# A change to a kernel

A Trainium2 kernel in raw Bass. Each change is traced through the code before it is run; then its result is given, and at the end why.

## The inputs

The reference program's inputs, by name, type and shape:

~~~text
x: float32 [64, 64, 256]
ctx_2048: float32 [64, 64, 256]
mask_1xSxS2_ff0: float32 [1, 64, 64]
L0_attn_W_in: float32 [256, 1288]
L0_attn_conv_w: float32 [768, 4]
L0_attn_conv_b: float32 [768]
L0_attn_dt_bias: float32 [8]
L0_attn_A_log: float32 [8]
L0_attn_D_param: float32 [8]
L0_attn_norm_w: float32 [512]
L0_attn_W_out: float32 [512, 256]
L0_xattn_Wq: float32 [256, 2048]
L0_xattn_bq: float32 [2048]
L0_xattn_Wk: float32 [256, 512]
L0_xattn_bk: float32 [512]
L0_xattn_Wv: float32 [256, 512]
L0_xattn_bv: float32 [512]
L0_xattn_Wo: float32 [2048, 256]
L0_xattn_qn_w: float32 [128]
L0_xattn_kn_w: float32 [128]
L0_ffn_w_gate: float32 [1024, 256]
L0_ffn_w_up: float32 [1024, 256]
L0_ffn_w_down: float32 [256, 1024]
L0_ffn_ln_weight: float32 [1024]
~~~

## The kernel

This version passes the check below. Parts that the changes do not touch are left out, as marked.

~~~python
from contextlib import ExitStack
import numpy as np
import concourse.bass as bass
# ... lines 4 to 9 stand in the diff
AX = mybir.AxisListType
P = 128
SEQ = 64
D = 256
DC = D // P
PKW = 32
NG = P // PKW
DI = 512
# ... lines 18 to 20 left out
XCH = DI // P
TAPS = 4
LN_EPS = 1e-5
NH, NKV, HD = 16, 4, 128
# ... lines 25 to 35 left out
        self.sem, self.rate, self.k = sem, rate, k
def after(eng, step, tiles):
    if not isinstance(tiles, int) or tiles > 0:
        eng.wait_ge(step.sem, tiles * step.rate - (step.rate - step.k - 1))
def count(eng, step, value):
    if not isinstance(value, int) or value > 0:
        eng.wait_ge(step.sem, value)
def bcast(ap, shape):
    return ap.to_broadcast(shape)
def decoder_layer(nc, x, ctx_2048, mask, W_in, conv_w, conv_b, dt_bias, A_log, D_param, norm_w, W_out,
                  Wq, bq, Wk, bk, Wv, bv, Wo, qn_w, kn_w, w_gate, w_up, w_down, ln_weight, out):
    B = x.shape[0]
    TILES = B * SEQ // P
# ... lines 49 to 51 left out
    with ExitStack() as ctx:
# ... lines 53 to 56 left out
        ident = sb("ident", [P, P])
# ... lines 58 to 95 left out
        m_xn = sb("m_xn", [P, D])
        m_xnT = sb("m_xnT", [P, DC, P])
# ... lines 98 to 112 left out
        m_sq = sb("m_sq", [P, XCH, P])
        ssy = sb("ssy", [P, 3])
        c_in = sb("c_in", [P, D])
# ... lines 116 to 120 left out
        x_xn = sb("x_xn", [P, D])
        xcT = sb("xcT", [P, 2 * DC, P])
        c_hi = sb("c_hi", [P, DC, P], F32R)
        c_lo = sb("c_lo", [P, DC, P], F32R)
        kb = sb("kb", [P, NKV, HD])
        ksq = sb("ksq", [P, NKV, HD])
        kss = sb("kss", [P, 3, NKV])
        kT = sb("kT", [P, NKV, P])
        vb = sb("vb", [P, NKV * HD])
        qT = sb("qT", [P, 2, NH, SEQ])
        q2 = sb("q2", [P, 2, NH, SEQ])
# ... lines 132 to 142 left out
        o_f = [ksq[:].rearrange("p a b -> p (a b)").rearrange("p (h l) -> p h l", h=8),
               th[:, 0:XCH, :].rearrange("p a b -> p (a b)").rearrange("p (h l) -> p h l", h=8)]
        wo_stage = stage[:, 1, :].rearrange("p (h n) -> p h n", h=NH // 2)
        wk = pT[:].rearrange("p j n -> p (j n)").rearrange("p (c n) -> p c n", c=DC)
        x_f = sb("x_f", [P, D])
        x3 = sb("x3", [P, D])
        f_st = sb("f_st", [P, 6])
        f_mv = sb("f_mv", [P, 4])
        f_xn = sb("f_xn", [P, D])
        f_qb = sb("f_qb", [P, D], BF16)
# ... lines 153 to 161 left out
        w_abs = q2[:].rearrange("p a h s -> p (a h s)")
        h_q = sb("h_q", [P, 2 * FF], BF16)
# ... lines 164 to 169 stand in the diff
          w_bc_l w_in_l w_conv w_rate w_bq w_qk w_skip w_out_l w_small w_q_l w_attn w_o_l w_kv w_gate_l w_up_l w_down_l
          c_memset c_ident c_select c_later c_consts c_round p_exp p_scaled p_wout p_qk p_hi p_lo p_ohi p_olo
          q_sum q_tot q_mean q_step q_bf q_t q_evac
# ... lines 173 to 179 stand in the diff
          x_sum0+x_inv0+x_sum1+x_inv1 x_p0+x_p1 x_PT0+x_PT1 x_pT0+x_pT1 x_O0+x_O1
          x_oh00+x_of00+x_oh11+x_oh01+x_of11+x_oh10 x_ol00+x_ol11 x_ol01+x_ol10 x_out x_x2
          f_copy f_stats+f_mean f_veps+f_rstd f_xn f_am+f_am2+f_r+f_s f_q1+f_q2 f_T f_qTc
# ... lines 183 to 202 left out
        x_Obank = [[X2, X1], [X0, F1]]
        x_Qbank = [X0, X1, X2, X0]
        last_G, last_U = [M0, M1], {TILES - 2: [F0, M2], TILES - 1: [X2, X0]}
# ... lines 206 to 208 left out
        def is_last(t):
            return isinstance(t, int) and t == TILES - 1
        def up_banks(t, n):
            if isinstance(t, int) and t >= TILES - 2:
                return last_G[n], last_U[t][n]
            return F1, F0
        def turn_bank(t):
            return M2 if isinstance(t, int) and t >= TILES - 2 else F0
        def tiles(i):
            return [i + 2 - k if 0 <= i + 2 - k < TILES else None for k in range(7)]
        @block.sync
        def _(sp):
# ... lines 221 to 226 left out
            def load_x(t):
                after(sp, s["m_xn"], t)
                sp.sem_inc(s["sp_waited"].sem, 1)
                count(sp, s["x_loaded"], t * 16)
                sp.sem_inc(s["sp_waited"].sem, 1)
                sp.dma_start(x_in[:], x_t[t]).then_inc(s["x_loaded"].sem, 16)
            def load_xm(t):
                after(sp, s["m_x1"], t)
                sp.sem_inc(s["sp_waited"].sem, 1)
                count(sp, s["xm_loaded"], t * 16)
# ... lines 237 to 243 stand in the diff
                sp.dma_start(c_in[:], ctx_t[t]).then_inc(s["c_loaded"].sem, 16)
            def store(t):
                after(sp, s["f_x3"], t + 1)
                sp.sem_inc(s["sp_waited"].sem, 1)
# ... lines 248 to 253 stand in the diff
                after(sp, s["f_out"], t)
                sp.sem_inc(s["sp_waited"].sem, 1)
                count(sp, s["f_hT"], t * 16)
                sp.sem_inc(s["sp_waited"].sem, 1)
                sp.dma_start_transpose(h_qT, h_qb).then_inc(s["f_hT"].sem, 16)
            def body(i):
                if not isinstance(i, int) or i + 2 < TILES:
                    load_x(i + 2)
                if not isinstance(i, int) or i < TILES:
                    load_xm(i)
                if not isinstance(i, int) or 0 < i < TILES:
# ... lines 265 to 270 stand in the diff
                sp.dma_start(w_stage[n].rearrange("p (j n) -> p j n", n=cols), w.rearrange("(j p) n -> p j n", p=P)
                             ).then_inc((s["w_gate_l"], s["w_up_l"], s["w_down_l"])[n].sem, 16)
            load_stage(0, w_gate, D)
            load_x(1)
            load_stage(1, w_up, D)
            sp.dma_start(w_out[:], W_out.rearrange("(j p) n -> p j n", p=P)).then_inc(s["w_out_l"].sem, 16)
            load_stage(2, w_down, FF)
            sp.dma_start(c_in[:], ctx_t[0]).then_inc(s["c_loaded"].sem, 16)
# ... lines 279 to 281 left out
            body(0)
# ... lines 283 to 287 left out
            sp.dma_start(bk_r[:], row(bk, NKV * HD)).then_inc(s["w_attn"].sem, 16)
            sp.dma_start(bv_r[:], row(bv, NKV * HD)).then_inc(s["w_attn"].sem, 16)
# ... lines 290 to 292 left out
            body(1)
            sp.wait_ge(s["p_olo"].sem, NH // 2)
            sp.dma_start(wo_stage, wo_rows[:, NH // 2:, :]).then_inc(s["w_o_l"].sem, 16)
            for i in range(2, 5):
                body(i)
            with sp.Fori(5, TILES - 2) as i:
                body(i)
            for i in range(TILES - 2, TILES + 4):
                body(i)
            sp.wait_ge(s["out_stored"].sem, 16 * TILES)
        @block.gpsimd
        def _(pool):
            g = nc.gpsimd
            g.memset(ident[:], 0.0).then_inc(s["c_memset"].sem, 1)
# ... lines 307 to 319 left out
            g.tensor_copy(identb[:], ident[:]).then_inc(s["c_ident"].sem, 1)
# ... lines 321 to 324 left out
            def ready(step, tiles):
                after(pool, step, tiles)
                pool.sem_inc(s["g_waited"].sem, 1)
# ... lines 328 to 334 left out
            def m_dt_log(t):
# ... lines 336 to 350 left out
                count(pool, s["m_log"], t * LOG + 8)
                g.tensor_tensor(lo, lo, r2, ALU.mult).then_inc(s["m_log"].sem, 1)
                count(pool, s["m_log"], t * LOG + 9)
                g.tensor_tensor(lo, lo, r2, ALU.add).then_inc(s["m_log"].sem, 1)
                count(pool, s["m_log"], t * LOG + 10)
# ... lines 356 to 364 left out
            def m_decay_in(t):
                after(pool, s["m_dAl"], t + 1)
                after(pool, s["m_seg"], t)
                g.tensor_tensor(seg_hi[:], bcast(causal[:, :].unsqueeze(1), [P, NHM, SEQ]),
                                bcast(dtA_hi[:].bitcast(F32).unsqueeze(2), [P, NHM, SEQ]), ALU.mult).then_inc(s["m_Rh"].sem, 1)
                g.tensor_tensor(seg_lo[:], bcast(causal[:, :].unsqueeze(1), [P, NHM, SEQ]),
                                bcast(dtA_lo[:].unsqueeze(2), [P, NHM, SEQ]), ALU.mult).then_inc(s["m_Rl"].sem, 1)
            def m_skip(t):
                after(pool, s["m_xs"], t + 1)
                after(pool, s["m_y"], t)
                g.tensor_tensor(xd[:], xc[:, 0:XCH, :], bcast(d_ch[:, :].unsqueeze(2), [P, XCH, P]),
                                ALU.mult).then_inc(s["m_xd"].sem, 1)
            def m_rms(t):
                ready(s["m_ssy"], t + 1)
                g.tensor_scalar(ssy[:, 1:2], ssy[:, 0:1], 1.0 / DI, 4.0 * LN_EPS, ALU.mult, ALU.add).then_inc(s["m_v4"].sem, 1)
                after(pool, s["m_v4"], t + 1)
                g.tensor_tensor(ssy[:, 2:3], ssy[:, 1:2], minus_half[:, 0:1], ALU.pow).then_inc(s["m_ry"].sem, 1)
            def x_norm(t):
                inv_sqrt(t, s["x_mean"], s["x_veps"], s["x_rstd"], x_mv, LN_EPS)
            def x_khat(t):
                ready(s["x_ksq"], t + 1)
# ... lines 386 to 399 stand in the diff
                g.tensor_tensor(c_lo[:], xcT[:, DC:, :], c_hi[:].bitcast(F32), ALU.subtract).then_inc(s["x_clo"].sem, 1)
            def x_mask(t, n):
                after(pool, x_s1[1], t + 1)
                g.tensor_tensor(pr_half[n], pr_half[n], bcast(mask2[:, :].unsqueeze(1), [P, NPAIR, SEQ]),
                                ALU.add).then_inc(x_s2[n].sem, 1)
            def x_sub(t, n):
                after(pool, x_mx[n], t + 1)
                g.tensor_tensor(pr_half[n], pr_half[n], bcast(mx[:, n, 0, :].unsqueeze(2), [P, NPAIR, SEQ]),
                                ALU.subtract).then_inc(x_s4[n].sem, 1)
            def x_prob(t, n):
                after(pool, x_inv[n], t + 1)
                g.tensor_tensor(pr_half[n], pr_half[n], bcast(mx[:, n, 2, :].unsqueeze(2), [P, NPAIR, SEQ]),
# ... lines 412 to 422 left out
            def w_qk_scale():
# ... lines 424 to 426 left out
                g.tensor_scalar(qk_w[:, 2:3], qk_w[:, 2:3], float(HD) ** -0.5, None, ALU.mult).then_inc(s["p_qk"].sem, 1)
# ... lines 428 to 432 left out
            def w_out_scale():
                pool.wait_ge(s["w_out_l"].sem, 16)
                g.tensor_tensor(w_out[:], w_out[:], bcast(nw[:, :].unsqueeze(2), [P, XCH, D]), ALU.mult).then_inc(s["p_wout"].sem, 1)
# ... lines 436 to 527 left out
            def body(ms, mn, m, xa, xb, f, fb, extra=None):
                if xb is not None:
                    x_mask(xb, 0)
                    x_mask(xb, 1)
                if f is not None:
                    f_norm(f)
                if xb is not None:
                    x_sub(xb, 0)
                    x_sub(xb, 1)
                if m is not None:
                    m_decay_in(m)
                if xb is not None:
                    x_prob(xb, 0)
                    x_prob(xb, 1)
                if ms is not None:
                    m_norm(ms)
                if m is not None:
                    m_skip(m)
                if xa is not None:
                    x_split(xa)
                if f is not None:
                    f_scales(f)
                if xb is not None:
                    x_o_low(xb, 0)
                    x_o_low(xb, 1)
                if xa is not None:
                    x_rms(xa)
                if m is not None:
                    m_rms(m)
                if xa is not None:
                    x_khat(xa)
                if f is not None:
                    f_rms(f)
                if m is not None:
                    x_norm(m)
                if mn is not None:
                    m_dt_log(mn)
# ... lines 565 to 577 left out
        def _(act):
            sc = nc.scalar
# ... lines 580 to 585 left out
            for u in range(2):
                act.dma_start(d_ch[u * HP:(u + 1) * HP, :],
                              D_param.rearrange("(j u) -> u j", u=2)[u:u + 1].to_broadcast([HP, XCH]),
                              allow_slow_non_contiguous=True).then_inc(s["w_skip"].sem, 16)
            act.dma_start(nw[:], norm_w.rearrange("(j p) -> p j", p=P), allow_slow_non_contiguous=True).then_inc(s["w_skip"].sem, 16)
            def w_sum(n):
                act.wait_ge((s["w_gate_l"], s["w_up_l"], s["w_down_l"])[n].sem, 16)
                count(act, s["q_sum"], n)
                sc.activation(w_abs, w_stage[n], ACT.Abs, accum_out=wsum[:, n:n + 1]).then_inc(s["q_sum"].sem, 1)
            def w_ternary(n):
                act.wait_ge(s["q_step"].sem, 2 * n + 2)
                sc.activation(w_tern[n], w_stage[n], ACT.Identity, bias=round_c[:, 0:1]).then_inc(s["q_bf"].sem, 1)
            def w_turned(n):
                for half in range(2):
                    act.wait_ge(s["q_t"].sem, 2 * n + half + 1)
                    w = (wgT, wuT, wdT)[n][:].rearrange("p a b -> p (a b)")
                    sc.copy(w[:, half * 1024:(half + 1) * 1024], (F0, F1)[half][:, :].bitcast(BF16)).then_inc(s["q_evac"].sem, 1)
            def x_hold(t):
                after(act, s["m_x1"], t + 1)
                after(act, s["x_copy"], t)
                sc.copy(x_k[:], x1[:]).then_inc(s["x_hold"].sem, 1)
            def x_keep(t):
                after(act, s["x_hold"], t + 1)
                after(act, s["x_x2"], t)
                sc.copy(x_x[:], x_k[:]).then_inc(s["x_copy"].sem, 1)
            def f_keep(t):
                after(act, s["x_x2"], t + 1)
                after(act, s["f_x3"], t)
                sc.copy(x_f[:], x2[:]).then_inc(s["f_copy"].sem, 1)
# ... lines 615 to 620 stand in the diff
            def m_tap_bc(t):
                after(act, s["m_X2"], t + 1)
                after(act, s["m_raw"], t + 1)
                after(act, s["m_G"], t)
                for j in range(XCH, NCH):
                    last = sc.activation(xc[:, j, :], M0[:, (j - XCH) * P:(j - XCH + 1) * P], ACT.Identity,
                                         bias=cb[:, j:j + 1], scale=cw[:, j, TAPS - 1:TAPS])
                last.then_inc(s["m_tapb"].sem, 1)
            def m_tap_x(t):
                after(act, s["m_X1"], t + 1)
                after(act, s["m_y"], t)
                for j in range(XCH):
                    last = sc.activation(xc[:, j, :], M2[:, j * P:(j + 1) * P], ACT.Identity,
                                         bias=cb[:, j:j + 1], scale=cw[:, j, TAPS - 1:TAPS])
                last.then_inc(s["m_tapa"].sem, 1)
            def m_tanh_z(t):
                after(act, s["m_Z"], t + 1)
                after(act, s["m_yf"], t)
                sc.activation(zs[:], M1[:, :].rearrange("p (j n) -> p j n", j=XCH), ACT.Tanh, scale=0.5).then_inc(s["m_tz"].sem, 1)
            def m_tanh_bc(t):
                after(act, s["m_convb"], t + 1)
                sc.activation(th[:, XCH:NCH, :], xc[:, XCH:NCH, :], ACT.Tanh).then_inc(s["m_tb"].sem, 1)
            def m_tanh_x(t):
                after(act, s["m_conva"], t + 1)
                sc.activation(th[:, 0:XCH, :], xc[:, 0:XCH, :], ACT.Tanh).then_inc(s["m_ta"].sem, 1)
            def m_decay(t):
                after(act, s["m_seg"], t + 1)
                after(act, s["m_Ma"], t)
                sc.activation(decay[:], M1[:, :].rearrange("p (h l) -> p h l", h=NHM), ACT.Exp).then_inc(s["m_E"].sem, 1)
            def m_square(t):
                after(act, s["m_yf"], t + 1)
                after(act, s["m_ssy"], t)
# ... lines 653 to 659 stand in the diff
                    after(act, x_ol[0][0], xb + 1)
# ... lines 661 to 666 stand in the diff
                              scale=qk_w[:, 2:3]).then_inc(s["x_kT"].sem, 1)
            def x_q_bias(t, g):
                after(act, x_Q[g], t + 1)
                for n in range(4):
                    last = sc.activation(qT[:, :, 4 * g + n, :], x_Qbank[g][:, n * P:(n + 1) * P].rearrange("p (a n) -> p a n", a=2),
                                         ACT.Identity, bias=bqT[:, 4 * g + n:4 * g + n + 1])
                last.then_inc(x_qb[g].sem, 1)
            def x_q_square(t, g):
# ... lines 675 to 677 left out
                sc.activation(q2[:, :, 4 * g:4 * g + 4, :], qT[:, :, 4 * g:4 * g + 4, :], ACT.Square).then_inc(x_q2[g].sem, 1)
            def x_sums_copy(xa, m):
                after(act, s["x_ss"], (m if xa is None else xa + 1) + 1)
                sc.copy(ssr[:], M2[:, 0:2 * P]).then_inc(s["x_ssc"].sem, 1)
            def x_exp(t, n):
                after(act, x_s4[n], t + 1)
                sc.activation(pr_half[n], pr_half[n], ACT.Exp).then_inc(x_ex[n].sem, 1)
            def x_pT_copy(t, n):
                after(act, x_PT[n], t + 1)
                sc.copy(pT[:, 4 * n:4 * n + 4, :],
                        x_PTbank[n][:, :].rearrange("p (c n) -> p c n", c=4)).then_inc(x_pT[n].sem, 1)
            def x_o_high(t, n, a):
# ... lines 690 to 692 left out
                sc.copy(o_hi[:, 8 * n:8 * n + 8, a, :],
                        x_Obank[n][a][:, :].rearrange("p (h l) -> p h l", h=8)).then_inc(x_oh[n][a].sem, 1)
            def x_o_copy(t, n):
                sc.copy(o_f[n], x_Obank[n][n][:, :].rearrange("p (h l) -> p h l", h=8)).then_inc(x_of[n].sem, 1)
            def w_o_high(n):
                act.wait_ge(s["w_o_l"].sem, 16 * n + 16)
                sc.copy(wo_hi[:, 8 * n:8 * n + 8, :], wo_stage).then_inc(s["p_ohi"].sem, 1)
            def f_T_copy(t):
                after(act, s["f_T"], t + 1)
                sc.copy(f_qT[:], turn_bank(t)[:, 0:P].bitcast(BF16).rearrange("p (c n) -> p c n", c=DC)).then_inc(s["f_qTc"].sem, 1)
            def f_tanh(t, n):
# ... lines 704 to 707 left out
                sc.activation(h[:, n * 512:(n + 1) * 512], up_banks(t, n)[0][:, :], ACT.Tanh,
                              scale=f_sc[:, 5:6]).then_inc((s["f_t0"], s["f_t1"])[n].sem, 1)
# ... lines 710 to 713 left out
            def a_exp():
                act.wait_ge(s["w_rate"].sem, 16 * W_RATE)
                sc.activation(a_neg[:], a_neg[:], ACT.Exp).then_inc(s["p_exp"].sem, 1)
                act.wait_ge(s["p_scaled"].sem, 2)
            def w_kv_high():
                act.wait_ge(s["w_kv"].sem, 32)
                sc.copy(wk_hi[:], wk).then_inc(s["p_hi"].sem, 1)
                sc.copy(wv_hi[:], wv).then_inc(s["p_hi"].sem, 1)
            def f_square(t):
                after(act, s["f_h1"], t + 1)
                after(act, s["f_css"], t)
                sc.activation(h_sq, h, ACT.Square, accum_out=f_sc[:, 4:5]).then_inc(s["f_ss"].sem, 1)
            def fill():
# ... lines 727 to 737 left out
                m_xnT_copy(1)
# ... lines 739 to 759 left out
                m_xnT_copy(2)
                x_q_square(0, 2)
                x_q_square(0, 3)
                m_square(1)
                x_sums_copy(0, 1)
# ... lines 765 to 770 stand in the diff
                m_tanh_bc(2)
                m_tanh_z(2)
# ... lines 773 to 793 left out
                m_xnT_copy(3)
# ... lines 795 to 801 left out
                x_o_high(0, 1, 0)
                x_sums_copy(1, 2)
# ... lines 804 to 812 stand in the diff
            def tail(f, fm, x):
                x_exp(x, 0)
                x_exp(x, 1)
                f_T_copy(fm)
                f_tanh(fm, 0)
                x_pT_copy(x, 0)
                x_pT_copy(x, 1)
                f_tanh(fm, 1)
# ... lines 821 to 826 left out
                f_square(fm)
                f_keep(fm)
# ... lines 829 to 834 left out
            def body(ms, mn, m, xa, xb, f, fb, extra=None):
                if xa is not None:
# ... lines 837 to 842 stand in the diff
                    w_turned(2)
                if xb is not None:
# ... lines 845 to 859 left out
                    x_pT_copy(xb, 1)
                if xa is not None:
# ... lines 862 to 869 stand in the diff
                    x_o_high(xb, 0, 1)
                if f is not None:
# ... lines 872 to 889 left out
                if mn is not None:
                    m_dt_exp(mn)
                if f is not None:
                    f_square(f)
# ... lines 894 to 903 stand in the diff
            act.wait_ge(s["c_round"].sem, 1)
            fill()
            body(*tiles(3), extra=3)
            body(*tiles(4))
            with act.Fori(5, TILES - 2) as i:
                body(i + 2, i + 1, i, i - 1, i - 2, i - 3, i - 4)
            for i in range(TILES - 2, TILES + 1):
                body(*tiles(i))
            tail(TILES - 3, TILES - 2, TILES - 1)
        @block.vector
        def _(dve):
            v = nc.vector
            def statistics(t, src, st, mv, stats, mean):
                v.bn_stats(st[:], src).then_inc(stats.sem, 1)
                after(dve, stats, t + 1)
                dve.sem_inc(s["v_waited"].sem, 1)
# ... lines 920 to 923 left out
            def m_spread(t):
                count(dve, s["x_loaded"], t * 16 + 16)
                v.bn_stats(m_st[:], x_in[:]).then_inc(s["m_stats"].sem, 1)
            def m_average(t):
                after(dve, s["m_stats"], t + 1)
# ... lines 929 to 935 stand in the diff
                v.tensor_tensor(dts[:, 0, :], M0[:, 2 * P:2 * P + NHM], dtb[:], ALU.add).then_inc(s["m_raw"].sem, 1)
                after(dve, s["m_raw"], t + 1)
# ... lines 938 to 947 left out
            def conv(t, bank, lo, hi, ready, done, base):
                after(dve, ready, t + 1)
                for back in range(1, TAPS):
                    if back > 1:
                        count(dve, s["m_tap"], t * 4 + base + back - 1)
# ... lines 953 to 958 left out
            def m_conv_bc(t):
                conv(t, M0, XCH, NCH, s["m_tapb"], s["m_convb"], 0)
            def m_conv_x(t):
                conv(t, M2, 0, XCH, s["m_tapa"], s["m_conva"], 2)
            def m_silu_bc(t):
                after(dve, s["m_tb"], t + 1)
                v.scalar_tensor_tensor(out=xc[:, XCH:NCH, :], in0=th[:, XCH:NCH, :], scalar=1.0,
                                       in1=xc[:, XCH:NCH, :], op0=ALU.add, op1=ALU.mult).then_inc(s["m_bc"].sem, 1)
            def m_silu_x(t):
                after(dve, s["m_ta"], t + 1)
                v.scalar_tensor_tensor(out=xc[:, 0:XCH, :], in0=th[:, 0:XCH, :], scalar=1.0,
                                       in1=xc[:, 0:XCH, :], op0=ALU.add, op1=ALU.mult).then_inc(s["m_xs"].sem, 1)
# ... lines 971 to 977 left out
            def m_mix(t):
# ... lines 979 to 981 left out
                v.tensor_tensor(mw[:], decay[:], bcast(gm[:, :].unsqueeze(1), [P, NHM, SEQ]), ALU.mult).then_inc(s["m_Ma"].sem, 1)
# ... lines 983 to 987 left out
            def m_skip(t):
# ... lines 989 to 995 left out
                last.then_inc(s["m_y"].sem, 1)
            def m_gate(t):
                after(dve, s["m_y"], t + 1)
                v.tensor_tensor(yT[:], yT[:], zs[:], ALU.mult).then_inc(s["m_yf"].sem, 1)
            def m_total(t):
                after(dve, s["x_ssT"], t + 1)
                v.tensor_reduce(ssy[:, 0:1], M2[:, 2 * P:3 * P].rearrange("p (g r) -> p g r", g=NG)[:, :, 2],
                                AX.X, ALU.add).then_inc(s["m_ssy"].sem, 1)
            def m_residual(t):
# ... lines 1005 to 1008 left out
                v.scalar_tensor_tensor(out=x1[:], in0=M2[:, 0:D], scalar=ssy[:, 2:3], in1=x_m[:],
                                       op0=ALU.mult, op1=ALU.add).then_inc(s["m_x1"].sem, 1)
# ... lines 1011 to 1016 left out
            def x_kv(t):
                after(dve, s["x_K"], t + 1)
                v.tensor_tensor(kb[:].rearrange("p a b -> p (a b)"), X2[:, :], bk_r[:], ALU.add).then_inc(s["x_kb"].sem, 1)
# ... lines 1020 to 1033 left out
            def x_q_mean(t):
                after(dve, s["x_ssT"], t + 2)
                v.tensor_scalar(rq[:, 0, :].rearrange("p (a r g) -> p a r g", a=2, r=2),
                                M2[:, 2 * P:4 * P].rearrange("p (a g r) -> p a r g", a=2, g=NG)[:, :, 0:2, :],
                                1.0 / HD, RMS_EPS, ALU.mult, ALU.add).then_inc(s["x_qv"].sem, 1)
            def x_scale(t, a):
                after(dve, x_S[a], t + 1)
                after(dve, s["x_rq"], t + 1)
                v.tensor_tensor(pr[:, :, a, :], (X0, X1)[a][:, :].rearrange("p (j e) -> p j e", j=NPAIR),
                                bcast(rq[:, 1, a * NPAIR:(a + 1) * NPAIR].unsqueeze(2), [P, NPAIR, SEQ]),
                                ALU.mult).then_inc(x_s1[a].sem, 1)
# ... lines 1045 to 1052 left out
            def x_residual(t):
# ... lines 1054 to 1056 left out
                v.tensor_tensor(x2[:], X1[:, 0:D], x_x[:], ALU.add).then_inc(s["x_x2"].sem, 1)
            def f_stats(t):
                after(dve, s["x_x2"], t + 1)
                statistics(t, x2[:], f_st, f_mv, s["f_stats"], s["f_mean"])
# ... lines 1061 to 1119 left out
            def w_means():
                dve.wait_ge(s["q_tot"].sem, 1)
                v.tensor_scalar(wmean[:], F0[:, 0:3], 1.0 / (D * FF), QUANT_EPS, ALU.mult, ALU.max).then_inc(s["q_mean"].sem, 1)
# ... lines 1123 to 1129 left out
            def fill():
# ... lines 1131 to 1187 left out
                x_scale(0, 0)
                x_scale(0, 1)
# ... lines 1190 to 1216 left out
                m_conv_bc(3)
                w_round(2)
# ... lines 1219 to 1226 stand in the diff
                f_range(fm)
                x_max(x, 0)
                x_max(x, 1)
                f_quant(fm)
# ... lines 1231 to 1233 left out
                f_gate(fm, 0)
                f_value(fm, 0)
                x_o_low(x, 0, 1)
                x_o_low(x, 1, 0)
                f_gate(fm, 1)
                f_value(fm, 1)
                f_weight(fm)
                f_residual(f)
                f_highest(fm)
                f_hquant(fm)
                x_residual(x)
                f_stats(x)
# ... lines 1246 to 1248 left out
                f_residual(fm)
# ... lines 1250 to 1253 left out
                f_weight(x)
                f_highest(x)
# ... lines 1256 to 1265 stand in the diff
                if xb is not None:
                    x_max(xb, 1)
# ... lines 1268 to 1276 left out
                if ms is not None:
                    m_average(ms)
# ... lines 1279 to 1289 left out
                if ms is not None:
                    m_norm(ms)
# ... lines 1292 to 1309 left out
                if mn is not None:
                    m_dt(mn)
                if m is not None:
                    m_total(m)
                if mn is not None:
                    m_dt_ratio(mn)
# ... lines 1316 to 1324 left out
                if mn is not None:
                    m_silu_z(mn)
                    m_conv_bc(mn)
# ... lines 1328 to 1330 left out
                    x_residual(xb)
                if mn is not None:
# ... lines 1333 to 1340 stand in the diff
            v.tensor_copy(causal[SEQ:P, :], upper[SEQ:P, SEQ:P]).then_inc(s["c_select"].sem, 1)
            dve.wait_ge(s["c_select"].sem, 5)
            v.tensor_copy(later_r[:], later[:]).then_inc(s["c_later"].sem, 1)
            m_spread(0)
            m_average(0)
            m_norm(0)
# ... lines 1347 to 1358 stand in the diff
            mm = nc.tensor.matmul
            def split_product(out, left, right, first, last):
# ... lines 1361 to 1363 left out
            def m_transpose(t):
                after(pe, s["m_xn"], t + 1)
                after(pe, s["m_Gm"], t)
                for c in range(DC):
                    last = nc.tensor.transpose(M0[:, c * P:(c + 1) * P], m_xn[:, c * P:(c + 1) * P], ident[:])
                last.then_inc(s["m_T"].sem, 1)
            def m_project_bc(t):
                after(pe, s["m_xnT"], t + 1)
                after(pe, s["m_y"], t)
                for j in range(XCH, NCH):
                    for c in range(DC):
                        mm(M0[:, (j - XCH) * P:(j - XCH + 1) * P], w_in[:, c, DI + j * P:DI + (j + 1) * P],
                           m_xnT[:, c, :], start=(c == 0), stop=(c == DC - 1))
                for c in range(DC):
                    last = mm(M0[:, 2 * P:2 * P + NHM], m_xnT[:, c, :], w_in[:, c, DI + NCH * P:],
                              start=(c == 0), stop=(c == DC - 1))
                last.then_inc(s["m_X2"].sem, 1)
            def m_project_x(t):
                after(pe, s["m_x1"], t)
                for j in range(XCH):
                    for c in range(DC):
                        last = mm(M2[:, j * P:(j + 1) * P], w_in[:, c, DI + j * P:DI + (j + 1) * P],
                                  m_xnT[:, c, :], start=(c == 0), stop=(c == DC - 1))
                last.then_inc(s["m_X1"].sem, 1)
            def m_project_z(t):
                after(pe, s["m_E"], t)
                after(pe, s["m_xnT"], t + 1)
                for j in range(XCH):
# ... lines 1392 to 1400 left out
            def m_scores(t):
                after(pe, s["m_bc"], t + 1)
                for a in range(2):
                    half = slice(a * SEQ, (a + 1) * SEQ)
                    last = mm(M0[half, 320:320 + SEQ], xc[:, XCH, half], xc[:, XCH + 1, half], start=True, stop=True)
                last.then_inc(s["m_G"].sem, 1)
            def m_x_turn(t):
                after(pe, s["m_xs"], t + 1)
                for j in range(XCH):
                    last = nc.tensor.transpose(M2[:, j * P:(j + 1) * P], xc[:, j, :], ident[:])
                last.then_inc(s["m_Xtr"].sem, 1)
            def m_mix(t, mn):
                if mn is not None:
                    after(pe, s["m_xnT"], mn + 1)
                after(pe, s["m_Ma"], t + 1)
                after(pe, s["m_Xdt"], t + 1)
                pe.sem_inc(s["p_waited"].sem, 1)
                for j in range(XCH):
# ... lines 1419 to 1423 left out
                last.then_inc(s["m_Y"].sem, 1)
            def m_output(t, xa):
                if xa is not None:
                    after(pe, s["x_qv"], xa + 1)
                after(pe, s["m_ssy"], t + 1)
                after(pe, s["m_yf"], t + 1)
                for j in range(XCH):
                    last = mm(M2[:, 0:D], yT[:, j, :], w_out[:, j, :], start=(j == 0), stop=(j == XCH - 1))
# ... lines 1432 to 1443 stand in the diff
                    after(pe, s["x_scaled0"], t)
                    after(pe, s["x_TT"], t + 1)
# ... lines 1446 to 1449 left out
                for n in range(4 * g, 4 * g + 4):
                    for c in range(DC):
                        last = mm(x_Qbank[g][:, (n % 4) * P:(n % 4 + 1) * P], wq[:, c, n * HD:(n + 1) * HD],
                                  xcT[:, c, :], start=(c == 0), stop=(c == DC - 1))
                last.then_inc(x_Q[g].sem, 1)
            def x_sums(xa, m):
                if m is not None:
                    after(pe, s["m_y"], m + 1)
                if xa is not None:
                    after(pe, x_q2[3], xa + 1)
                    for r in range(2):
                        for g in range(NG):
                            j = r * NG + g
                            last = mm(M2[g * PKW:(g + 1) * PKW, 0:2 * P], pick[:, r, :],
                                      q2[:, :, 2 * j:2 * j + 2, :].rearrange("p a h s -> p a (h s)"),
                                      start=(r == 0), stop=(r == 1 and m is None))
                if m is not None:
                    after(pe, s["m_sq"], m + 1)
                    for g in range(NG):
                        last = mm(M2[g * PKW:(g + 1) * PKW, 0:P], pick[:, 2, :], m_sq[:, g, :], start=xa is None, stop=True)
                last.then_inc(s["x_ss"].sem, 1)
            def x_sums_turn(xa, m):
                after(pe, s["x_ssc"], (m if xa is None else xa + 1) + 1)
                pe.sem_inc(s["p_waited"].sem, 1)
                for a in range(2 if xa is not None else 1):
                    last = nc.tensor.transpose(M2[:, 2 * P + a * P:2 * P + (a + 1) * P],
                                               ssr[:, a * P:(a + 1) * P], ident[:])
# ... lines 1477 to 1658 left out
            def tail(f, fm, x):
# ... lines 1660 to 1673 left out
                f_down(fm)
                f_transpose(x)
                after(pe, s["f_h1"], fm + 1)
# ... lines 1677 to 1680 left out
            def body(ms, mn, m, xa, xb, f, fb, extra=None):
# ... lines 1682 to 1704 left out
                    x_p_turn(xb, 1, xa)
                if m is not None:
# ... lines 1707 to 1714 stand in the diff
                    m_mix(m, mn)
                if f is not None:
# ... lines 1717 to 1727 left out
                if mn is not None:
                    m_project_bc(mn)
# ... lines 1730 to 1733 left out
                if mn is not None:
                    m_project_z(mn)
# ... lines 1736 to 1745 left out
            body(*tiles(3), extra=3)
            body(*tiles(4))
            with pe.Fori(5, TILES - 2) as i:
# ... lines 1749 to 1770 left out
~~~

## The check

Each version is built for the chip and then run in the instruction-level simulator with its race detector on. The run must end, and the outputs must be finite and agree with the reference within bounds. A version can fail by a data race, a semaphore race, a deadlock, NaN or inf, wrong values, a read of memory that it has not written, or a refusal by the build. The simulator fills memory that was never written with NaN and refuses most reads of bytes that still belong to an earlier tile.

## Change 1, to the kernel above

~~~diff
--- before.py
+++ after.py
@@ -4,6 +4,7 @@
 from concourse import mybir
 F32 = mybir.dt.float32
 BF16 = mybir.dt.bfloat16
+U16 = mybir.dt.uint16
 F32R = mybir.dt.float32r
 ACT = mybir.ActivationFunctionType
 ALU = mybir.AluOpType
@@ -164,6 +165,12 @@
         w_tern = [h_q[:]] * 3
         h_qb = h_q[:, 0:FF]
         h_qT = h_q[:, FF:2 * FF].rearrange("p (c n) -> p c n", c=FC)
+        m_halves = m_sq[:, 0:XCH // 2, :].rearrange("p a b -> p (a b)").bitcast(U16)
+        m_halvesT = m_sq[:, XCH // 2:, :].rearrange("p a b -> p (a b)").bitcast(U16).rearrange("p (g n) -> p g n", g=2 * DC)
+        c_flat = q2[:].rearrange("p a h s -> p (a h s)")
+        c_halves = c_flat[:, 0:D].bitcast(U16)
+        c_halvesT = c_flat[:, D:2 * D].bitcast(U16).rearrange("p (g n) -> p g n", g=2 * DC)
+        M_TURN, C_TURN = 4, 2
         bank = [ctx.enter_context(nc.psum_tensor(f"bank{n}", [P, 512], F32)) for n in range(8)]
         M0, M1, M2, X0, X1, X2, F0, F1 = bank
         names = """p_waited v_waited g_waited sp_waited a_waited x_loaded c_loaded out_stored
@@ -173,7 +180,7 @@
           xm_loaded m_stats+m_mean m_veps+m_rstd m_xn m_T m_xnT m_X2+m_Z+m_X1 m_tapb+m_tapa
           m_raw+m_rl+m_nabs m_u m_up+m_rec+m_ratio m_log m_dt+m_dtA m_dAh+m_dAl m_Rh+m_Rl m_seg m_E m_tz m_zs
           m_tap m_convb+m_conva m_tb+m_ta m_bc+m_xs m_G m_Gm+m_Ma m_Xtr m_Xdt m_xd
-          m_Y m_y+m_yf m_sq m_ssy m_v4+m_ry m_out m_x1
+          m_Y m_y+m_yf m_sq m_ssy m_v4+m_ry m_out m_x1 m_planes m_turned c_planes c_turned c_xT
           x_hold x_copy x_stats+x_mean x_veps+x_rstd x_xn x_T x_TT x_K+x_V x_kb+x_vb x_ksq x_kv+x_rk+x_kh
           x_chi+x_clo x_KT x_kT x_Q0+x_Q1+x_Q2+x_Q3 x_qb1 x_qb0+x_qb2+x_qb3 x_sq0+x_sq1+x_sq2+x_sq3 x_ss x_ssc x_ssT x_qv x_rq
           x_S0+x_S1 x_scaled0+x_scaled1 x_masked0+x_masked1 x_mx0+x_mx1 x_less0+x_less1 x_ex0+x_ex1
@@ -237,7 +244,10 @@
                 sp.sem_inc(s["sp_waited"].sem, 1)
                 sp.dma_start(x_m[:], x_t[t]).then_inc(s["xm_loaded"].sem, 16)
             def load_ctx(t):
-                after(sp, s["x_T"], t)
+                if isinstance(t, int) and t <= C_TURN:
+                    after(sp, s["x_T"], t)
+                else:
+                    count(sp, s["c_planes"], t - C_TURN)
                 sp.sem_inc(s["sp_waited"].sem, 1)
                 count(sp, s["c_loaded"], t * 16)
                 sp.sem_inc(s["sp_waited"].sem, 1)
@@ -248,6 +258,18 @@
                 count(sp, s["out_stored"], t * 16)
                 sp.sem_inc(s["sp_waited"].sem, 1)
                 sp.dma_start(out_t[t], x3[:]).then_inc(s["out_stored"].sem, 16)
+            def turn_m(t):
+                count(sp, s["m_planes"], t - M_TURN + 1)
+                sp.sem_inc(s["sp_waited"].sem, 1)
+                count(sp, s["m_turned"], (t - M_TURN) * 16)
+                sp.sem_inc(s["sp_waited"].sem, 1)
+                sp.dma_start_transpose(m_halvesT, m_halves).then_inc(s["m_turned"].sem, 16)
+            def turn_c(t):
+                count(sp, s["c_planes"], t - C_TURN + 1)
+                sp.sem_inc(s["sp_waited"].sem, 1)
+                count(sp, s["c_turned"], (t - C_TURN) * 16)
+                sp.sem_inc(s["sp_waited"].sem, 1)
+                sp.dma_start_transpose(c_halvesT, c_halves).then_inc(s["c_turned"].sem, 16)
             def turn_h(t):
                 after(sp, s["f_hq2"], t + 1)
                 sp.sem_inc(s["sp_waited"].sem, 1)
@@ -265,6 +287,10 @@
                     load_ctx(i)
                 if not isinstance(i, int) or i > 3:
                     store(i - 4)
+                if not isinstance(i, int) or M_TURN <= i + 2 < TILES:
+                    turn_m(i + 2)
+                if not isinstance(i, int) or C_TURN <= i < TILES:
+                    turn_c(i)
                 if not isinstance(i, int) or 2 < i < TILES + 2:
                     turn_h(i - 3)
             def load_stage(n, w, cols):
@@ -386,14 +412,13 @@
                 g.tensor_scalar(kss[:, 1, :], kss[:, 0, :], 1.0 / HD, RMS_EPS, ALU.mult, ALU.add).then_inc(s["x_kv"].sem, 1)
                 after(pool, s["x_kv"], t + 1)
                 g.tensor_tensor(kss[:, 2, :], kss[:, 1, :], minus_half[:, 0:NKV], ALU.pow).then_inc(s["x_rk"].sem, 1)
-                after(pool, s["x_rk"], t + 1)
-                g.tensor_tensor(kb[:], kb[:], bcast(kss[:, 2, :].unsqueeze(2), [P, NKV, HD]),
-                                ALU.mult).then_inc(s["x_kh"].sem, 1)
             def x_rms(t):
                 after(pool, s["x_qv"], t + 1)
                 g.tensor_tensor(rq[:, 1, :], rq[:, 0, :], minus_half[:, :], ALU.pow).then_inc(s["x_rq"].sem, 1)
             def x_split(t):
                 after(pool, s["x_TT"], t + 1)
+                if not isinstance(t, int) or t >= C_TURN:
+                    count(pool, s["c_xT"], t - C_TURN + 1)
                 ready(s["x_V"], t)
                 g.tensor_copy(c_hi[:], xcT[:, DC:, :]).then_inc(s["x_chi"].sem, 1)
                 after(pool, s["x_chi"], t + 1)
@@ -615,6 +640,26 @@
             def m_xnT_copy(t):
                 after(act, s["m_T"], t + 1)
                 sc.copy(m_xnT[:], M0[:, 0:D].rearrange("p (c n) -> p c n", c=DC)).then_inc(s["m_xnT"].sem, 1)
+            def m_split_halves(t):
+                after(act, s["m_xn"], t + 1)
+                count(act, s["m_turned"], (t - M_TURN) * 16)
+                sc.copy(m_halves.rearrange("p (g n) -> p g n", g=2),
+                        m_xn[:].bitcast(U16).rearrange("p (n g) -> p g n", g=2)).then_inc(s["m_planes"].sem, 1)
+            def m_join_halves(t):
+                count(act, s["m_turned"], (t - M_TURN + 1) * 16)
+                after(act, s["m_X1"], t)
+                sc.copy(m_xnT[:].rearrange("p c n -> p (c n)").bitcast(U16).rearrange("p (n g) -> p g n", g=2),
+                        m_halvesT.rearrange("p (g c) n -> p g (c n)", g=2)).then_inc(s["m_xnT"].sem, 1)
+            def c_split_halves(t):
+                count(act, s["c_loaded"], t * 16 + 16)
+                count(act, s["c_turned"], (t - C_TURN) * 16)
+                sc.copy(c_halves.rearrange("p (g n) -> p g n", g=2),
+                        c_in[:].bitcast(U16).rearrange("p (n g) -> p g n", g=2)).then_inc(s["c_planes"].sem, 1)
+            def c_join_halves(t):
+                count(act, s["c_turned"], (t - C_TURN + 1) * 16)
+                after(act, s["x_clo"], t)
+                sc.copy(xcT[:, DC:, :].rearrange("p c n -> p (c n)").bitcast(U16).rearrange("p (n g) -> p g n", g=2),
+                        c_halvesT.rearrange("p (g c) n -> p g (c n)", g=2)).then_inc(s["c_xT"].sem, 1)
             def m_dt_exp(t):
                 after(act, s["m_nabs"], t + 1)
                 sc.activation(dts[:, 2, :], dts[:, 1, :], ACT.Exp).then_inc(s["m_u"].sem, 1)
@@ -653,7 +698,8 @@
                 sc.activation(m_sq[:], yT[:], ACT.Square).then_inc(s["m_sq"].sem, 1)
             def x_T_copy(t):
                 after(act, s["x_T"], t + 1)
-                sc.copy(xcT[:], X2[:, :].rearrange("p (c n) -> p c n", c=2 * DC)).then_inc(s["x_TT"].sem, 1)
+                chunks = 2 * DC if isinstance(t, int) and t < C_TURN else DC
+                sc.copy(xcT[:, 0:chunks, :], X2[:, 0:chunks * P].rearrange("p (c n) -> p c n", c=chunks)).then_inc(s["x_TT"].sem, 1)
             def x_k_square(t, xb):
                 after(act, s["x_kb"], t + 1)
                 if xb is not None:
@@ -661,6 +707,11 @@
                 for n in range(NKV):
                     last = sc.activation(ksq[:, n, :], kb[:, n, :], ACT.Square, accum_out=kss[:, 0, n:n + 1])
                 last.then_inc(s["x_ksq"].sem, 1)
+            def x_khat(t):
+                after(act, s["x_rk"], t + 1)
+                for n in range(NKV):
+                    last = sc.activation(kb[:, n, :], kb[:, n, :], ACT.Copy, scale=kss[:, 2, n:n + 1])
+                last.then_inc(s["x_kh"].sem, 1)
             def x_kT_copy(t):
                 after(act, s["x_KT"], t + 1)
                 sc.activation(kT[:], X2[:, :].rearrange("p (c n) -> p c n", c=NKV), ACT.Copy,
@@ -765,6 +816,7 @@
                 x_k_square(0, None)
                 m_dt_exp(2)
                 m_tap_bc(2)
+                x_khat(0)
                 w_turned(0)
                 act.wait_ge(s["p_qk"].sem, 2)
                 x_kT_copy(0)
@@ -804,9 +856,13 @@
                 x_k_square(1, 0)
                 m_dt_exp(3)
                 m_tap_bc(3)
+                m_split_halves(4)
+                c_split_halves(2)
                 m_tanh_z(3)
+                x_khat(1)
                 m_tanh_bc(3)
                 x_kT_copy(1)
+                c_join_halves(2)
                 w_ternary(2)
                 x_keep(1)
                 x_hold(2)
@@ -837,6 +893,8 @@
                     x_T_copy(xa)
                 if m is not None:
                     m_tap_x(m)
+                if mn is not None:
+                    m_join_halves(mn)
                 if xa is not None:
                     x_q_bias(xa, 0)
                 if extra == 3:
@@ -862,8 +920,6 @@
                     x_q_square(xa, 1)
                 if xb is not None:
                     x_o_high(xb, 0, 0)
-                if mn is not None:
-                    m_xnT_copy(mn)
                 if xb is not None:
                     x_o_copy(xb, 0)
                     x_o_high(xb, 1, 1)
@@ -894,10 +950,21 @@
                     f_keep(f)
                 if mn is not None:
                     m_tap_bc(mn)
+                if m is not None:
+                    c_split_halves(m)
+                if ms is not None:
+                    m_split_halves(ms)
+                if mn is not None:
                     m_tanh_z(mn)
+                if xa is not None:
+                    x_khat(xa)
+                if mn is not None:
                     m_tanh_bc(mn)
                 if xa is not None:
                     x_kT_copy(xa)
+                if m is not None:
+                    c_join_halves(m)
+                if xa is not None:
                     x_keep(xa)
                 if m is not None:
                     x_hold(m)
@@ -929,7 +996,10 @@
                 dve.sem_inc(s["v_waited"].sem, 1)
                 v.bn_aggr(m_mv[:, 0:2], m_st[:]).then_inc(s["m_mean"].sem, 1)
             def m_norm(t):
-                after(dve, s["m_T"], t)
+                if isinstance(t, int) and t <= M_TURN:
+                    after(dve, s["m_T"], t)
+                else:
+                    count(dve, s["m_planes"], t - M_TURN)
                 normalise(t, x_in[:], m_mv, m_xn, s["m_rstd"], s["m_xn"])
             def m_dt(t):
                 after(dve, s["m_X2"], t + 1)
@@ -1219,8 +1289,8 @@
                 x_residual(0)
                 m_silu_bc(3)
                 x_norm(2)
-                f_stats(0)
             def tail(f, fm, x):
+                f_stats(fm)
                 x_scale(x, 0)
                 x_scale(x, 1)
                 f_norm(fm)
@@ -1256,10 +1326,12 @@
                 f_hquant(x)
                 f_turned(x)
                 f_residual(x)
+            def begin(i):
+                x_scale(i - 2, 0)
+                x_scale(i - 2, 1)
+                f_stats(i - 3)
             def body(ms, mn, m, xa, xb, f, fb, extra=None):
                 if xb is not None:
-                    x_scale(xb, 0)
-                    x_scale(xb, 1)
                     x_max(xb, 0)
                 if ms is not None:
                     m_spread(ms)
@@ -1333,8 +1405,6 @@
                     m_silu_bc(mn)
                 if m is not None:
                     x_norm(m)
-                if xb is not None:
-                    f_stats(xb)
             dve.wait_ge(s["c_select"].sem, 2)
             v.memset(later[SEQ:P, 0:SEQ], 0.0).then_inc(s["c_select"].sem, 1)
             v.tensor_copy(causal[0:SEQ, :], upper[0:SEQ, 0:SEQ]).then_inc(s["c_select"].sem, 1)
@@ -1347,12 +1417,18 @@
             fill()
             dve.wait_ge(s["c_consts"].sem, 4)
             dve.wait_ge(s["w_small"].sem, 16 * W_SMALL)
+            begin(3)
             body(*tiles(3), extra=3)
+            begin(4)
             body(*tiles(4))
+            begin(5)
             with dve.Fori(5, TILES - 2) as i:
                 body(i + 2, i + 1, i, i - 1, i - 2, i - 3, i - 4)
-            for i in range(TILES - 2, TILES + 1):
+                begin(i + 1)
+            for i in range(TILES - 2, TILES):
                 body(*tiles(i))
+                begin(i + 1)
+            body(*tiles(TILES))
             tail(TILES - 3, TILES - 2, TILES - 1)
         @block.tensor
         def _(pe):
@@ -1432,12 +1508,13 @@
                 last.then_inc(s["m_out"].sem, 1)
             def x_transpose(t):
                 after(pe, s["x_xn"], t + 1)
-                count(pe, s["c_loaded"], t * 16 + 16)
                 after(pe, s["x_kT"], t)
                 for c in range(DC):
-                    nc.tensor.transpose(X2[:, c * P:(c + 1) * P], x_xn[:, c * P:(c + 1) * P], ident[:])
-                for c in range(DC):
-                    last = nc.tensor.transpose(X2[:, (DC + c) * P:(DC + c + 1) * P], c_in[:, c * P:(c + 1) * P], ident[:])
+                    last = nc.tensor.transpose(X2[:, c * P:(c + 1) * P], x_xn[:, c * P:(c + 1) * P], ident[:])
+                if isinstance(t, int) and t < C_TURN:
+                    count(pe, s["c_loaded"], t * 16 + 16)
+                    for c in range(DC):
+                        last = nc.tensor.transpose(X2[:, (DC + c) * P:(DC + c + 1) * P], c_in[:, c * P:(c + 1) * P], ident[:])
                 last.then_inc(s["x_T"].sem, 1)
             def x_queries(t, g):
                 if g == 0:
@@ -1707,8 +1784,6 @@
                     m_x_turn(m)
                 if xb is not None:
                     x_attend(xb, 0, xa)
-                if mn is not None:
-                    m_transpose(mn)
                 if xb is not None:
                     x_attend(xb, 1, xa)
                 if m is not None:
~~~

### Trace

1. Hunks in order.
 - `U16` is added.
 - Views: `m_halves` and `m_halvesT` over `m_sq`, `c_halves` and `c_halvesT` over `q2`; `M_TURN, C_TURN = 4, 2`.
 - Semaphores `m_planes m_turned c_planes c_turned c_xT` are added.
 - SP: `load_ctx` waits on `c_planes`; `turn_m` and `turn_c` are new and called before `turn_h`.
 - Pool: the `kb` scaling leaves; `x_split` waits on `c_xT`.
 - ACT: split and join copies, a shorter `x_T_copy`, a new `x_khat`; fill and body are changed.
 - DVE: `m_norm` waits on `m_planes`; `x_scale` and `f_stats` move into `begin`.
 - PE: ctx transposes only for t < 2; `m_transpose(mn)` leaves the body.

2. Sizes. `m_sq` holds 4*128 = 512 fp32. `m_halves` is the first 256 fp32 = 512 U16, and `m_halvesT` the other 256 viewed as [4, 128]. `c_flat` has 2048 fp32; `c_halves` takes 0..255 (a=0, heads 0..3) and `c_halvesT` takes 256..511 (heads 4..7). All are in bounds and do not overlap. Little SBUF is added, since these are views.

3. Is the data movement right? The split writes plane g, element n from U16 element 2n+g. The transpose takes [128, 512] into blocks (g c), each holding 128 columns turned, the same form as `h_qT`. The join writes element (c n), half g. With c = 0, 1 this gives `m_xnT[p, c, n] = m_xn[n, c*128+p]`, which the PE transpose gave. ScalarE computes in fp32; U16 values to 65535 are integers below 2^24 and pass exactly. The Trainium skill asks for a 2-byte type, a multiple of 16 partitions and an SBUF destination; these hold, though it names bf16 and fp16, not uint16. Its warning about two transposing streams does not apply: all three transposes are issued on SP.

4. First trips of the m path. Fill ends with `m_split_halves(4)`, after `m_xnT_copy(3)`. `count(m_planes, 1)` opens SP `turn_m(4)` in `body(2)`. `body(3)` is ms=5, mn=4, m=3, xa=2, xb=1, f=0. `m_join_halves(4)` waits `m_turned` 16 and `m_X1` for tile 3, then makes the fifth `m_xnT`, which `after(pe, s["m_xnT"], t + 1)` needs. `m_split_halves(5)` waits `m_turned` 16 and makes `m_planes` 2. DVE `m_norm(5)` waits `m_planes` 1, so `m_xn` has been read. Loop trip i=7: `m_split(9)` waits 80, `m_join(8)` waits 80, which are turns 4..8. Last: `m_split(TILES-1)` in trip TILES-3, `turn_m(TILES-1)` there, join in `body(TILES-2)`. Counts agree.

5. First trips of the c path. Fill: `c_split(2)` waits `c_loaded` 48, makes `c_planes` 1; `turn_c(2)` is in SP `body(2)`; `c_join(2)` waits 16 and makes `c_xT` 1. `x_split(2)` in `body(3)` waits `c_xT` 1. `load_ctx(3)` waits `c_planes` 1, so `c_in` is free. `x_T_copy(2)` copies two chunks, and `x_transpose(2)` writes two. Tiles 0 and 1 keep the old path. `c_join(t)` waits `x_clo` for t-1, so both readers of the high `xcT` half are done.

6. Do the borrowed bytes collide with `m_sq` and `q2`? PE `x_sums` reads both and counts `x_ss`; in fill, `x_sums_copy(1, 2)` stands before the splits and waits for it. In the body the call of `x_sums_copy` is left out, so its place is not proven; fill has it before `m_dt_exp`, and the splits come after that. `m_square(m)` overwrites `m_halvesT` after the join: join, `m_xnT`, PE `m_mix(m, mn)`, `m_Y`, `m_yf`, `m_square`, a full chain. For `q2`, the next `x_q_square` follows `c_join` on ACT; `x_hold` in between waits for `x_keep`'s completion, issued after `c_join` on the strict-FIFO queue. This closes it. Other aliases of `q2` or `m_sq` in left-out lines cannot be judged.

7. `m_transpose` also waited `m_Gm`. Does any M0 write lose an order? `m_project_bc` waits `m_y` of the prior tile, which follows that tile's M0 reads on DVE. `m_mix` waits `m_Ma`, later than `m_Gm`. It also still waits `m_xnT` for mn. No M0 write is left exposed in the printed lines.

8. `x_khat` now runs on ACT, while `x_kv+x_rk+x_kh` share one semaphore. Can increments mix? Pool makes 3t+1 and 3t+2, ACT waits 3t+2 and makes 3t+3. Pool's next `x_kv` waits `ready(s["x_ksq"], ...)`, which ACT counts in `x_k_square(t+1)`, queued after `x_khat(t)`. The increments are totally ordered. Two engines on one semaphore occur also in `c_select`, but it is the chain that closes this. `kb` is in SBUF and `ACT.Copy` with a [P, 1] scale is the form of `x_kT_copy`. The square's read of `kb` precedes the in-place write through `x_ksq`, `x_rk`.

9. Deadlock around `x_khat`. ACT reaches it after `m_tap_bc(mn)` and `m_tanh_z(mn)`, which needs PE `m_project_z(mn)`. If PE turned `kb` before `m_project_z`, a cycle would form: `x_kh`, `m_tanh_z`, `m_Z`. The PE place of that turn is left out. Evidence for later: `x_rk` is behind pool `m_rms(m)`, behind DVE `m_total(m)`, itself after `m_dt(mn)` needing `m_X2(mn)`. So the turn comes after `m_project_bc(mn)`; between bc and z stand only four lines, and `x_sums_turn` and `m_output` also need places. Not closed by a printed line; a residual risk.

10. SP order. In `body(i)`, `store(i-4)` precedes `turn_m(i+2)` and `turn_c(i)`, then `turn_h(i-3)`. `turn_m` waits `m_split(i+2)`, issued on ACT before `c_join(i)`, so the join's transpose is reachable. `m_split` needs `m_norm(i+2)`, fed by `load_x(i+2)` at the head of the same trip. `body(2)` stands after `p_olo`; the printed tail of ACT fill after `c_split` contains no `w_o_high`, so no cycle shows there. `turn_c(2)` precedes ACT's `w_ternary(2)` wait harmlessly.

11. DVE `begin`. `begin(3)` does `x_scale(1)`, `f_stats(0)`, both removed from their old places. The loop ends with `begin(TILES-2)`; then `begin(TILES-1)`, `begin(TILES)` give `x_scale(TILES-2)` and `f_stats(TILES-3)`; `tail` begins with `f_stats(TILES-2)`, then `x_scale(TILES-1)`. Every tile has each once. Swapping the two is a hazard if `x_S` waited on the statistics; its producers are left out, while `f_quant` follows `x_scale` in `tail`.

12. Weighing. The bookkeeping is consistent at first, middle and last trips. The riskiest access is the ACT split into `q2` and `m_sq`; `x_sums_copy`'s wait on `x_ss` closes it as far as printed. What remains is a deadlock at `x_khat` or an unseen alias, neither shown. A pass is forecast.

Verdict before the run: it passes the check (chance of passing: 70 in 100).

### Result

The version passed the check.

## Why change 1 passed

A near version deadlocked:

~~~text
DeadlockException: Deadlock detected!
simulate(): machine quiescent with 16 timeline(s) still parked — deadlock:
  The program has branches, so an instruction said to be still to come may never run.
  Core 0: DVE is stuck at I-3430 (Tenso
~~~

From that version to this one:

~~~diff
--- before.py
+++ after.py
@@ -955,4 +955,5 @@
                 if ms is not None:
                     m_split_halves(ms)
+                if mn is not None:
                     m_tanh_z(mn)
                 if xa is not None:
~~~

The change breaks one `if mn is not None:` group on ACT into several, and puts `m_split_halves(ms)` between `m_tap_bc(mn)` and `m_tanh_z(mn)`. The guard printed again before `m_tanh_z(mn)` keeps the count right.

By `tiles(i)`, ms = i + 2 and mn = i + 1. They part in one trip: in `body(*tiles(TILES - 2))` ms is `None` while mn is TILES - 1. Without the guard line, `m_tanh_z` falls under `if ms is not None`, so its call for the last tile is lost. No other printed line increments `m_tz`, which then stops at TILES - 1 instead of TILES.

The near version, which lacks just that line, ended with "DVE is stuck at I-3430 (Tenso". The stuck instruction is likely in `m_silu_z(mn)`; that function's body is left out and the message is cut, so the wait on `m_tz` is not shown. Rule, from the code: where `after(..., t + 1)` waits for every tile, every tile needs its one increment, because the wait counts them all.

The DMA hand-overs hold too: `count(act, s["m_turned"], ...)` guards the split's reuse and the join's read, and `m_planes` guards `m_xn`. No run on a chip is shown.

The trace in hindsight. One statement is false as worded: step 4 says that fill ends with `m_split_halves(4)`, but nine calls follow it there, from `c_split_halves(2)` to `x_hold(2)`; its counts do not rest on this. Steps 4, 5 and 11 decided the forecast: the counts recount right, for example 80 for both `m_split(9)` and `m_join(8)`, and each tile gets one `x_scale` and one `f_stats`. Step 4 walked to TILES - 2, where ms is `None`, yet never asked whether `m_tanh_z(mn)` keeps its own guard; that risk, the near version's, went unclosed.

Steps 6, 9, 10 and 11 leaned on left-out lines: the body's `x_sums_copy`, PE's turn of `kb`, the rest of `fill`, the producers of `x_S`. For the simulator, the pass settles step 9's feared cycle through `x_kh`, `m_tanh_z` and `m_Z`, and step 6's doubt over other aliases.

To carry over. When a change splits a guarded run of calls in a software pipeline to insert a call for another stage, check each call's guard in the draining trips, where one stage's tile is `None` and its neighbour's is not.
